# A change to a kernel

A Trainium2 kernel in raw Bass. Each change is traced through the code before it is run; then its result is given, and at the end why.

## The inputs

From the reference program:

~~~python
kernel_name = 'mk_cond_resid_d2_seqx_r2_36115d'
_drawn_inputs = setup_inputs
def setup_inputs(seed: int=0):
    np.random.seed(seed)
    _w = jnp.asarray
    def _rec_inputs():
        import jax
        import jax.numpy as jnp
        _rk = jax.random.key(seed)
        x = -7.109e-05 + 0.9999 * jax.random.normal(jax.random.fold_in(_rk, 1), (32, 128, 1024), jnp.float32)
        _lenS = 128 - jax.random.randint(jax.random.fold_in(_rk, 7), (32,), 0, max(1, 128 // 4) + 1, jnp.int32)
        _lenS2 = 128 - jax.random.randint(jax.random.fold_in(_rk, 8), (32,), 0, max(1, 128 // 4) + 1, jnp.int32)
        itok_B_1_198 = jax.random.randint(jax.random.fold_in(_rk, 11), (32,), 1, 199, jnp.int32)
        cond_1 = jax.random.uniform(jax.random.fold_in(_rk, 12), (32, 1), jnp.float32, 0.0, 1.37214)
        return (x, itok_B_1_198, cond_1)
    x, itok_B_1_198, cond_1 = _rec_inputs()
    def _L0_cond_setup():
        import jax, jax.numpy as jnp
        import numpy as np
        B, C, T = (128, 128, 1024)
        S, D = (200, 128)
        key = jax.random.key(seed)
        k1, k2, k3 = jax.random.split(key, 3)
        x = jax.random.normal(k1, (B, C, T), dtype=jnp.float32)
        conditions = jax.random.randint(k2, (B,), 0, S, dtype=jnp.int64)
        weights = jax.random.normal(k3, (S, C, D), dtype=jnp.float32) / jnp.sqrt(jnp.float32(C))
        return {'x': x, 'conditions': conditions, 'weights': weights}
    _L0_cond_all = _L0_cond_setup()
    _L0_cond_in = {k: v for k, v in _L0_cond_all.items() if k in ('weights',)}
    del _L0_cond_all
    def _L1_cond_setup():
        import jax, jax.numpy as jnp
        import numpy as np
        B, S, D_MODEL, NHEAD = (4, 1024, 1024, 16)
        HEAD_DIM = D_MODEL // NHEAD
        key = jax.random.key(seed)
        ks = jax.random.split(key, 6)
        scale = 1.0 / np.sqrt(D_MODEL)
        return {'hidden_states': jax.random.normal(ks[0], (B, S, D_MODEL), dtype=jnp.float32), 'attention_precision': jax.random.uniform(ks[1], (B, 1, 1), dtype=jnp.float32, minval=0.5, maxval=2.0), 'Wq': jax.random.normal(ks[2], (D_MODEL, D_MODEL), dtype=jnp.float32) * scale, 'Wk': jax.random.normal(ks[3], (D_MODEL, D_MODEL), dtype=jnp.float32) * scale, 'Wv': jax.random.normal(ks[4], (D_MODEL, D_MODEL), dtype=jnp.float32) * scale, 'Wo': jax.random.normal(ks[5], (D_MODEL, D_MODEL), dtype=jnp.float32) * scale}
    _L1_cond_all = _L1_cond_setup()
    _L1_cond_in = {k: v for k, v in _L1_cond_all.items() if k in ('Wq', 'Wk', 'Wv', 'Wo')}
    del _L1_cond_all
    return {'x': x, 'itok_B_1_198': itok_B_1_198, 'cond_1': cond_1, 'L0_cond_weights': _L0_cond_in['weights'], 'L1_cond_Wq': _L1_cond_in['Wq'], 'L1_cond_Wk': _L1_cond_in['Wk'], 'L1_cond_Wv': _L1_cond_in['Wv'], 'L1_cond_Wo': _L1_cond_in['Wo']}
def setup_inputs(seed=0):
    import zlib
    import numpy as np
    out = dict(_drawn_inputs(seed))
    spreads = {}
    factors = {}
    for name, (base, spread) in spreads.items():
        noise = np.random.default_rng([zlib.crc32(name.encode()), seed]).standard_normal(out[name].shape)
        drawn = base * np.exp(spread * noise) if base else spread * noise
        out[name] = jnp.asarray(drawn.astype(out[name].dtype))
    for name, factor in factors.items():
        out[name] = (out[name] * factor).astype(out[name].dtype)
    return out
~~~

## The kernel

This version passes the check below. Parts that the changes do not touch are left out, as marked.

~~~python
from contextlib import ExitStack
import numpy as np
import concourse.bass as bass
from concourse import mybir
B, S, D, H, HD = 32, 128, 1024, 16, 64
GB = 4
NG = B // GB
T = GB * S
DC = D // 128
NC = 4
NW = 200
NEG = -3.0e38
NGRP = 2 * NG
STEPS = 64
PAIR = 28
NP = B // 2
T_SEV = 64
T_ATT = T_SEV + PAIR * (NP - 2)
T_END = T_ATT + NGRP * STEPS
N_OUT = GB * 2
T_PAIR = T_END + N_OUT * DC
NPAIR = (NG - 1) * GB // 2
T_OUT = T_PAIR + NPAIR * PAIR
TICK = 4
T_START = -14
GROUP = (7, 0, 1, 2, 3, 4, 5, 6, 6, 7, 0, 1, 2, 3, 4, 5)
class At:
    def __init__(self):
        self.due = {}
    def put(self, t, item):
        self.due.setdefault(round(t * TICK), []).append(item)
    def __call__(self, tick):
        return self.due.get(tick, ())
def cond_attention(nc, x, idx, cond, w0, wq, wk, wv, wo, mask_d, ident_d, out):
    f32, f32r, i32 = mybir.dt.float32, mybir.dt.float32r, mybir.dt.int32
    ACT, ALU, AX = mybir.ActivationFunctionType, mybir.AluOpType, mybir.AxisListType.X
    pe, act, dve, pool, sp = nc.tensor, nc.scalar, nc.vector, nc.gpsimd, nc.sync
    x1_d = nc.dram_tensor("x1_scratch", [B, 128, D], f32).ap()
    xth_d = nc.dram_tensor("xth_scratch", [NG, 128, DC * T], f32).ap()
    xtl_d = nc.dram_tensor("xtl_scratch", [NG, 128, DC * T], f32).ap()
    v_d = nc.dram_tensor("v_scratch", [2, NG, 128, GB * 512], f32).ap()
    wh_d = nc.dram_tensor("wh_scratch", [4, 128, DC * 512], f32).ap()
    wl_d = nc.dram_tensor("wl_scratch", [4, 128, DC * 512], f32).ap()
    at_d = nc.dram_tensor("at_scratch", [NG, 128, DC * T], f32).ap()
    woh_d = nc.dram_tensor("woh_scratch", [8, 128, 4 * 512], f32).ap()
    wol_d = nc.dram_tensor("wol_scratch", [8, 128, 4 * 512], f32).ap()
    with ExitStack() as ctx:
        def sb(name, shape, dt=f32, where=ctx):
            return where.enter_context(nc.sbuf_tensor("t_" + name, shape, dt))
        def pb(name):
            return ctx.enter_context(nc.psum_tensor("p_" + name, [128, 512], f32))
        def sem(name):
            return ctx.enter_context(nc.semaphore(name))
        ident = sb("ident", [128, 128])
        mask = sb("mask", [128, 128])
        beta = sb("beta", [128, B])
        ix = sb("ix", [1, B], i32)
        ix2 = sb("ix2", [1, B], i32)
        st = sb("st", [128, 3, GB, 2])
        XH = [sb("XH0", [128, DC, T], f32r)]
        XL = [sb("XL0", [128, DC, T], f32r)]
        WSH, WSL = [None] * 7, [None] * 7
        def slot(n, where):
            WSH[n] = sb(f"WSH{n}", [128, 4, 512], f32r, where)
            WSL[n] = sb(f"WSL{n}", [128, 4, 512], f32r, where)
        with ExitStack() as early:
            for n in range(3):
                slot(n, early)
            with nc.sbuf_tensor("t_W0a", [128, DC, 512], f32) as tile:
                W0 = [tile]
            slot(3, early)
        WH, WL = [], []
        for n in range(2):
            WH.append(sb(f"WH{n}", [128, DC, 512], f32r))
            WL.append(sb(f"WL{n}", [128, DC, 512], f32r))
        with ExitStack() as early:
            slot(4, early)
            with nc.sbuf_tensor("t_W0b", [128, DC, 512], f32) as tile:
                W0.append(tile)
            slot(5, early)
        XH.append(sb("XH1", [128, DC, T], f32r))
        XL.append(sb("XL1", [128, DC, T], f32r))
        with ExitStack() as early:
            slot(6, early)
        with nc.sbuf_tensor("t_Y1", [128, DC, 256], f32) as tile:
            Y1 = tile
        with nc.sbuf_tensor("t_VV0", [128, GB, 8, 128], f32r) as tile:
            VV = [tile]
        VH = [sb("VH0", [128, GB, 512], f32r)]
        with nc.sbuf_tensor("t_R1", [128, 2, D], f32) as tile:
            R1 = tile
        VL = [sb("VL0", [128, GB, 512], f32r)]
        with ExitStack() as early:
            SH = sb("SH", [128, 4, 512], f32r, early)
            SL = sb("SL", [128, 4, 512], f32r, early)
        with ExitStack() as early:
            BH = sb("BH", [128, 4, 512], f32r, early)
            BL = sb("BL", [128, 4, 512], f32r, early)
        with nc.sbuf_tensor("t_VV1", [128, GB, 8, 128], f32r) as tile:
            VV.append(tile)
        VH.append(sb("VH1", [128, GB, 512], f32r))
        VL.append(sb("VL1", [128, GB, 512], f32r))
        with ExitStack() as early:
            XR = sb("XR", [128, DC, 256], f32, early)
            with nc.sbuf_tensor("t_TS1", [128, 4, 512], f32) as tile:
                TS = [None, tile]
            GA = sb("GA", [128, 3, 512], f32, early)
            SUM = sb("SUM", [128, 3, 512], f32, early)
            VR = sb("VR", [128, 4, 512], f32, early)
            with nc.sbuf_tensor("t_TS0", [128, 4, 512], f32) as tile:
                TS[0] = tile
            PR = [sb(f"PR{n}", [128, 512], f32, early) for n in range(2)]
            PRH = sb("PRH", [128, 512], f32r, early)
            TT = sb("TT", [128, 2, DC, 32], f32, early)
            XT = [sb(f"XT{n}", [128, D], f32, early) for n in range(3)]
            xh = [sb(f"xh{n}", [128, 512], f32r, early) for n in range(2)]
            xl = [sb(f"xl{n}", [128, 512], f32r, early) for n in range(2)]
            wr = [sb(f"wr{n}", [128, 128], f32, early) for n in range(4)]
            wh = sb("wh", [128, 128], f32r, early)
            wl = sb("wl", [128, 128], f32r, early)
        with nc.sbuf_tensor("t_VX", [128, GB, 512], f32) as tile:
            VX = tile
        WEH = sb("WEH", [128, 4, 512], f32r)
        with nc.sbuf_tensor("t_TB", [128, 4, 8, 32], f32) as tile:
            TB = tile
            with nc.sbuf_tensor("t_PT2", [128, GB, 256], f32) as tile:
                PT2 = tile
        WEL = sb("WEL", [128, 4, 512], f32r)
        PT = sb("PT", [128, GB, 256])
        xr = [sb(f"xr{n}", [128, D]) for n in range(2)]
        PP = sb("PP", [128, GB, 2, 128])
        with nc.sbuf_tensor("t_LATE", [128, 4, 512], f32) as tile:
            LATE = tile
        KH = sb("KH", [128, GB, 256], f32r)
        KL = sb("KL", [128, GB, 256], f32r)
        QH = sb("QH", [128, T], f32r)
        QL = sb("QL", [128, T], f32r)
        with nc.sbuf_tensor("t_PS", [128, 8, 2, 128], f32r) as tile:
            PS = tile
        PTH = sb("PTH", [128, GB, 256], f32r)
        PTL = sb("PTL", [128, GB, 256], f32r)
        AT = sb("AT", [128, 2, 2, 128])
        AC = sb("AC", [128, 2, 2, 128])
        with nc.sbuf_tensor("t_WR", [128, 2, 512], f32) as tile:
            WR = tile
        OH = sb("OH", [128, 512], f32r)
        OL = sb("OL", [128, 512], f32r)
        PJ = [pb(f"PJ{n}") for n in range(3)]
        SC = [pb("SC0"), pb("SC1")]
        PV2 = ctx.enter_context(nc.psum_tensor("p_PV", [128, 2, 512], f32))
        PV = [PV2[:, 0, :], PV2[:, 1, :]]
        LP = pb("LP")
        pe_q, pe_k, pe_v, pe_o = sem("q_block"), sem("k_block"), sem("v_block"), sem("o_block")
        pe_sc, pe_pv = sem("scores"), sem("values")
        pe_a, pe_b = sem("l0_product"), sem("l0_turned")
        act_w, dve_w = sem("w_high"), sem("w_low")
        act_q, dve_q = sem("q_high"), sem("q_low")
        act_k, dve_k = sem("k_high"), sem("k_low")
        act_v, act_vh, pool_vl = sem("v_out"), sem("v_high"), sem("v_low")
        pool_wi, act_wh, pool_wl = sem("l0_w_plus"), sem("l0_w_high"), sem("l0_w_low")
        act_xh, dve_xl, pool_xl, act_x1 = sem("l0_x_high"), sem("l0_x_low_dve"), sem("l0_x_low_pool"), sem("l0_x1")
        act_X, act_XR, dve_X, dve_XR = sem("x_high"), sem("x_raw"), sem("x_low"), sem("x_raw_rest")
        dve_T, act_T, dve_TL, l_T = sem("wv_sum"), sem("wv_sum_high"), sem("wv_sum_low"), [sem(f"load_wv{n}") for n in range(2)]
        pool_Z, act_S, dve_S = sem("x_sum"), sem("x_sum_high"), sem("x_sum_low")
        dve_tt = sem("x1_turned")
        pe_P, act_r, dve_g = sem("v_product"), sem("v_first_product"), sem("v_gathered")
        act_p, dve_p, s_p = sem("qk_high"), sem("qk_low"), sem("store_qk")
        l_p = [sem(f"load_qk{n}") for n in range(2)]
        l_W = [[sem(f"load_wq_wk{n}_{part}") for part in range(3)] for n in range(4)]
        l_W1 = sem("load_first_columns")
        act_Y, pool_Y = sem("y_high"), sem("y_low")
        dve_s, dve_m, act_e, dve_r = sem("masked"), sem("row_max"), sem("exp"), sem("row_recip")
        pool_n, dve_t = sem("normed"), sem("p_turned")
        act_pt, pool_pt, l_P = sem("pt_high"), sem("pt_low"), sem("load_pt")
        act_c, dve_M, pool_at = sem("at_other_rows"), sem("at_own_rows"), sem("at_out")
        dve_out = sem("out_row")
        dve_ix, dve_beta, pool_z = sem("index"), sem("beta"), sem("zeroed")
        l_ix, l_ident, l_mask, l_cond = sem("load_ix"), sem("load_ident"), sem("load_mask"), sem("load_cond")
        l_x = [sem(f"load_x{n}") for n in range(4)]
        l_w0 = [sem(f"load_w0_{n}") for n in range(4)]
        l_wv = [sem(f"load_wv_chunk{n}") for n in range(12)]
        l_XH = [sem(f"load_xh{n}") for n in range(2)]
        l_XL = [sem(f"load_xl{n}") for n in range(2)]
        l_V = [sem(f"load_v{n}") for n in range(2)]
        l_y = sem("load_y")
        l_x1 = [sem(f"load_x1_{n}") for n in range(4)]
        s_x1 = [sem(f"store_x1_{n}") for n in range(4)]
        s_xt = [sem(f"store_xt{n}") for n in range(2)]
        s_V = [sem(f"store_v{n}") for n in range(4)]
        s_at = [sem(f"store_at{k}") for k in range(2)]
        s_out = [sem(f"store_out{n}") for n in range(4)]
        l_rows = [sem(f"load_wo_rows{n}") for n in range(4)]
        pool_T = sem("wo_sum")
        act_O, dve_O, s_O = sem("wo_high"), sem("wo_low"), sem("store_wo")
        l_O = [sem(f"load_wo{n}") for n in range(8)]
        l_yp = [sem(f"load_pair{n}") for n in range(2)]
        l_xp = [sem(f"load_pair_x1_{n}") for n in range(2)]
        s_op = [sem(f"store_pair{n}") for n in range(2)]
        pool_S, act_A, dve_A = sem("pair_sum"), sem("pair_high"), sem("pair_low")
        pe_R, act_f, dve_c, pool_x = sem("product"), sem("first_product"), sem("gathered"), sem("x1_plus")
        step_at, sc_at, pv_at = At(), At(), At()
        mask_at, exp_at, recip_at, norm_at, turn_at, move_at, half_at, ptl_at, other_at, own_at, at_at = (At() for _ in range(11))
        q_ev, ql_ev, kh_ev, kl_ev, v_ev, v_store, v_split = (At() for _ in range(7))
        w_high, w_low = At(), At()
        l0_load, l0_w, l0_wi, l0_wh, l0_wl, l0_xh, l0_xl, l0_a, l0_x1, l0_b, l0_X, l0_XL = (At() for _ in range(12))
        l0_turn, l0_move, x_high, x_low = (At() for _ in range(4))
        X_store, X_load, V_load, y_load, y_high, y_low = (At() for _ in range(6))
        order, bank_of, before = [], {}, {}
        def block(kind, item):
            bank_of[kind, item] = len(order) % 3
            before[kind, item] = order[-3] if len(order) >= 3 else None
            order.append((kind, item))
        for n in range(2 * GB):
            block("v", n)
            for d in range(DC):
                step_at.put(8 * n + d, ("v", n, d))
            v_ev.put(8 * n + 8, n)
            v_store.put(8 * n + 9, n)
        for d in range(DC):
            w_high.put((-8.5, -7.75, -6, -2.75, -0.5, 0.5, 1.5, 2.5)[d], d)
            w_low.put((-7.5, -6.5, -5, -2, 0.5, 1.5, 2.5, 3.5)[d], d)
            w_high.put(4 + 2.75 * d, 8 + d)
            w_low.put(4.75 + 2.75 * d, 8 + d)
        def turned_by_dve(bb):
            return bb >= 6 and bb % 2 == 0
        def plan_l0(bb, p):
            l0_wi.put(p - 2, bb)
            l0_wh.put(p - (0.5 if bb == 1 else 1), bb)
            l0_wl.put(p - (0.25 if bb == 1 else 0.5), bb)
            for h in range(2):
                q = p + h
                l0_xh.put(q - 0.25 if not h else q - 1, (bb, h))
                l0_xl.put(q, (bb, h))
                l0_a.put(q + 3, (bb, h))
                l0_x1.put(q + 3.75, (bb, h))
                l0_b.put(q + 5, (bb, h))
                l0_X.put(q + 5.75, (bb, h))
                l0_XL.put(q + 6.75, (bb, h))
        def plan_l0_pair(bb, p):
            l0_load.put(p - (22 if bb == GB else 24), bb)
            l0_w.put(p - 32, bb)
            l0_wi.put(p - 13, bb)
            l0_wh.put(p - 9.75, bb)
            l0_wl.put(p - 9, bb)
            for h in range(2):
                q = p + 3 * h
                l0_xh.put(p + (-12, -9.5)[h], (bb, h))
                l0_xl.put(p + (-11, -8.5)[h], (bb, h))
                l0_a.put(q, (bb, h))
                l0_x1.put(q + 0.75, (bb, h))
                if turned_by_dve(bb):
                    l0_turn.put(p + (4.25, 7.5)[h], (bb, h))
                    l0_move.put(p + (5.5, 8.5)[h], (bb, h))
                    x_high.put(p + 10 + 0.75 * h, (bb, h))
                    x_low.put(p + 11 + 0.75 * h, (bb, h))
                else:
                    l0_b.put(q + 5, (bb, h))
                    l0_X.put(q + (6.5, 5.75)[h], (bb, h))
                    l0_XL.put(q + (8.25, 6.75)[h], (bb, h))
        l0_wi.put(-8, 0)
        l0_wh.put(-6.5, 0)
        l0_wl.put(-6, 0)
        for h in range(2):
            l0_xh.put(-10 + h, (0, h))
            l0_xl.put(-9.5 + h, (0, h))
            l0_a.put(-5.5 + h, (0, h))
            l0_x1.put(-4 + h, (0, h))
            l0_b.put(-3 + h, (0, h))
            l0_X.put(-2 + 0.75 * h, (0, h))
            l0_XL.put(-1.5 + h, (0, h))
        for b in range(1, GB):
            plan_l0(b, 8 * b - 9)
        for p in range(2, NP):
            t = T_SEV + PAIR * (p - 2)
            plan_l0_pair(2 * p, t - 30)
            plan_l0_pair(2 * p + 1, t - 16)
        T_load, T_add, T_high, T_low = At(), At(), At(), At()
        Z_add, S_high, S_low, r_at, g_at, P_at = (At() for _ in range(6))
        for c in range(4):
            T_load.put((10, 13, 30, 39)[c], c)
            for i in range(4):
                t = (24, 33, 42, 51)[c] + i
                T_add.put(t, (c, i))
                T_high.put(t + 1, (c, i))
                T_low.put(t + 2, (c, i))
        for p in range(2, NP):
            t = T_SEV + PAIR * (p - 2)
            X_store.put(t - 4, p)
            for i in range(4):
                Z_add.put(t + (-4.5, -3, -1.25, 0.25)[i], (p, i))
                S_high.put(t + (-1.25, 6, 9.5, 13.5)[i], (p, i))
                S_low.put(t + (-0.25, 7, 10.5, 14.5)[i], (p, i))
            for i in range(7):
                for d in range(4):
                    P_at.put(t + 4 * i + d, (p, i, d))
            r_at.put(t + 4.25, p)
            for i, d in enumerate((8, 16, 20, 24, 28)):
                g_at.put(t + d + 0.25, (p, i))
            for i, d in enumerate((12, 21, 25, 29)):
                n = 2 * GB + 4 * (p - 2) + i
                if i == 0:
                    v_ev.put(t + d + 0.25, n)
                v_store.put(t + d + 1.25, n)
        for p in range(2):
            X_store.put((27, 48)[p], p)
        def quiet(cell):
            return T_ATT + 16 * cell + 21 + 9.5
        p_load, p_split, W_load = At(), At(), At()
        for m in range(16):
            t = T_SEV + PAIR * (2 + m // 2) + (10.5, 23.25)[m % 2]
            p_load.put(t - 9, m)
            p_split.put(t, m)
        for m in range(16, 32):
            p_load.put(quiet(1) - 22 + 11 * (m - 16) if m < 18 else quiet(m - 16) + 2.5, m)
            p_split.put(quiet(m - 14), m)
        for t, item in ((-19.75, (0, 0)), (-11.75, (1, 0)), (-10.5, (0, 1)), (-4, (1, 1)), (3, (0, 2)), (10, (1, 2))):
            W_load.put(T_ATT + t, item)
        for j in range(NGRP):
            t0 = T_ATT + STEPS * j
            for c in range(NC):
                n = 4 * j + c
                for i, kind in enumerate("qk"):
                    block(kind, n)
                    for d in range(DC):
                        step_at.put(t0 + 16 * c + 8 * i + d, (kind, n, d))
                done = t0 + 16 * c + 8
                late = 2.5 if n else 0
                q_ev.put(done + late, n)
                ql_ev.put(done + late + 1, n)
                done += 8
                kh_ev.put(done + 0.25, n)
                kl_ev.put(done + 1, n)
                a = done + 5
                for u in range(GB):
                    k = u // 2
                    sc_at.put(a + k, GB * n + u)
                    mask_at.put(a + 1 + 2 * k, GB * n + u)
                    exp_at.put(a + (2, 3, 4, 5)[u], GB * n + u)
                move_at.put(a + 10, n)
                for k in range(2):
                    P = 2 * n + k
                    recip_at.put(a + 4 + 2 * k, P)
                    norm_at.put(a + 4.25 + 2 * k, P)
                    turn_at.put(a + 7.5 + 1.5 * k, P)
                    last = n == 4 * NGRP - 1
                    half_at.put(a + (20 if last else 25.25) + 0.5 * k, P)
                    ptl_at.put(a + (20.75 if last else 26) + 1.5 * k, P)
                    v = a + (27.25 + 3.25 * k if last else 29 + 4.5 * k)
                    own = v + (1.75 if n >= 4 * NGRP - 2 else (1.75, 8.5)[k])
                    for z in range(2):
                        pv_at.put(v, 2 * P + z)
                    other_at.put(v + 0.75, P)
                    own_at.put(own, P)
                    at_at.put(own + 1.25, P)
            if j and j != NG:
                for i in range(8):
                    X_load.put(t0 - STEPS + ((25.5, 41.5)[i // 4] if j in (1, NG + 1) else (9.5, 25.5, 41.5)[i // 3]), (j, i))
            for k in range(2):
                V_load.put(t0 + ((-11, 2.75)[k] if j == 0 else -38.5 + 16 * k if j == NG else -6.5), (j, k))
            for u in range(GB):
                v_split.put(t0 + ((17, 19, 27.75, 28.75)[u] if j == 0 else 3.75 + u + 14 * (u // 2)), (j, u))
        t = T_ATT + STEPS * (NG - 1)
        for d, item in ((41.5, (2, 1)), (41.5, (2, 0)), (57.5, (3, 1)), (57.5, (2, 2)), (73.5, (3, 2)), (73.5, (3, 0))):
            W_load.put(t + d, item)
        W1_load = At()
        for n in range(2):
            W1_load.put(t + 9.5 + 16 * n, n)
        for b in range(GB):
            t = T_END + (-70.5, -54.5, -38.5, -22.5)[b]
            y_load.put(t, b)
            y_high.put(t + (11.75 if b == 0 else 10), b)
            y_low.put(t + 12.75, b)
        turns = [(b, half) for half in (1, 0) for b in range(GB)]
        x1_load = At()
        for o in range(N_OUT):
            x1_load.put(T_END + ((-4, -4, 8, 10)[o] if o < 4 else 8 * o - 20), o)
        O_PLACE = (0, 1, 2, 3, 0, 1, 3, 2)
        O_load, O_add, O_split, O_fetch = At(), At(), At(), At()
        def O_cell(m):
            return quiet(18 + m if m < 10 else 26 + m)
        for c in range(4):
            for place, k in ((0, 6), (1, 5), (3, 7), (2, 7)):
                O_load.put(O_cell(8 * (c - 1) + k) + 2 if c else quiet(17) + 3, (c, place))
            for k in range(8):
                O_split.put(O_cell(8 * c + k), (c, k))
                if k >= 4:
                    O_add.put(O_cell(8 * c + k) - 6, (c, k))
        for k, high, low in ((3, -38.5, -54.5), (1, -22.5, -22.5), (0, -6.5, -6.5), (5, 8, 8), (2, 9.5, 9.5),
                             (6, 26.5, 26.5), (4, 38.5, 38.5), (7, 46, 46)):
            O_fetch.put(T_END + high, (k, 0))
            O_fetch.put(T_END + low, (k, 1))
        yp_load, xp_load, S_add, A_high, A_low, R_at, f_at, c_at, x_at, o_store = (At() for _ in range(10))
        for q in range(NPAIR):
            t = T_PAIR + PAIR * q
            early = t - PAIR
            yp_load.put(T_END + (24, 24.25)[q] if q < 2 else t - PAIR - 8, q)
            xp_load.put(t + 5 if q == 0 else t - PAIR + 8, q)
            for i in range(4):
                S_add.put(early + (1, 3, 7, 12)[i], (q, i))
            for i in range(7):
                A_high.put(early + (1, 2, 3, 5.5, 6.5, 10, 15)[i], (q, i))
                A_low.put(early + (2, 3, 4, 6.5, 7.5, 11, 16.5)[i], (q, i))
                R_at.put(t + 4 * i, (q, i))
            f_at.put(t + 4.25, q)
            for i, d in enumerate((8, 12, 16, 20, 24, 28)):
                c_at.put(t + d + 0.25, (q, i))
                if i in (1, 3, 4, 5):
                    o_store.put(t + d + 1, (q, i))
            for i, d in enumerate((11, 13, 17.5) if q == 0 else (5, 10, 17.5)):
                x_at.put(t + d, (q, i))
        for o in range(N_OUT):
            block("o", o)
        def four(tile):
            return tile.rearrange("p (k s) -> p k s", k=4)
        def x_slot(bb):
            return 3 if bb == 3 else bb % 3
        def x_tile(bb):
            if bb == 3:
                return XR[:, 0:4, :].rearrange("p d s -> p (d s)")
            return XT[x_slot(bb)][:]
        def x_uses(bb):
            return sum(x_slot(k) == x_slot(bb) for k in range(bb + 1))
        def x_prior(bb):
            return max((k for k in range(bb) if x_slot(k) == x_slot(bb)), default=None)
        def x1_stores(z):
            return sum(x_slot(k) == z for k in range(B))
        XHP, XLP = ([t[:].rearrange("p d t -> p (d t)").rearrange("p (b d t) -> p b d t", b=2, d=DC) for t in ts] for ts in (XH, XL))
        def x_place(tile, bb, chunks):
            return tile[0][:, bb % GB // 2, chunks, bb % 2 * 128:bb % 2 * 128 + 128]
        def x_chunk(tile, z, d):
            return tile[z][:, :, d, :]
        opening_banks = [LP, PV[1], SC[1], PV[0], SC[0]]
        def l0_bank(bb, h):
            return opening_banks[(2 * bb + h) % 5] if bb < GB else (LP, PV[1])[h]
        def l0_bank_before(bb, h):
            i = 2 * bb + h
            if bb < GB:
                return i - 4 if i >= 5 else 0
            return 2 * GB if bb == GB else i - 1
        def wv_load(wi):
            return wi if wi < DC else DC + (wi - DC) // 2
        def wv_tile(wi):
            half, d = divmod(wi, DC)
            k, d = divmod(d, 4)
            high, low = ((WSH[(0, 2)[k]], WSL[(0, 2)[k]]) if half == 0 else (BH, BL) if k == 0 else (WSH[6], WSL[6]))
            return high[:, d, :], low[:, d, :]
        def raw_wv(c):
            return [TS[c % 2][:, n, :] for n in range(4)]
        T_PLACE = (0, 1, 3, 2)
        T_SLOT = (4, 3, 1, 5)
        def raw_x(p, b, k):
            return XR[:, 4 * k:4 * k + 4, b * 128:(b + 1) * 128]
        ACT_MOVES = ((0, 1, 2, 3, 4, 5, 6, 7), (0, 1, 2, 3, 4, 5, 6, 7))
        def moves(bb, h, engine):
            return [(i, 2 * h + k) for i in range(4) for k in range(2) if ((i + 4 * k) in ACT_MOVES[h]) == (engine is act)]
        def raw_done(engine, bb, h):
            n = 0
            for k in range(GB, bb + 1):
                if not turned_by_dve(k):
                    n += 1
                else:
                    for g in range(h + 1 if k == bb else 2):
                        n += len(moves(k, g, engine))
            return n
        def half_turns(bb, h):
            return sum(turned_by_dve(k) for k in range(bb)) * 2 + h + 1
        def products_turned(bb, h):
            return sum(not turned_by_dve(k) for k in range(bb)) * 2 + h + 1
        def move_to(bb, i, j):
            b = bb % 2
            return XR[32 * j:32 * j + 32, :, 128 * b + 32 * i:128 * b + 32 * i + 32]
        def move_from(i, j):
            return TT[32 * i:32 * i + 32, j % 2]
        def wait_moved(engine, bb, h):
            engine.wait_ge(act_XR, raw_done(act, bb, h))
            engine.wait_ge(dve_XR, raw_done(dve, bb, h))
        def wait_x_free(engine, bb):
            p, b = divmod(bb, 2)
            k = p - 2
            if b == 0:
                engine.wait_ge(pool_Z, 4 * (k - 1) + 4)
            else:
                engine.wait_ge(pool_Z, 4 * (k - 1) + 1)
                engine.wait_ge(dve_S, 4 * (k - 1) + 2)
            if turned_by_dve(bb - 2):
                engine.wait_ge(dve_X, 2 * (bb - 2) + 2)
        def x_sum(i):
            return (four(SUM[:, 0, :]), four(SUM[:, 1, :]), raw_x(0, 1, 0), four(SUM[:, 2, :]))[i]
        S_ORDER = (1, 2, 0, 3)
        def v_operand(p, i):
            if i in (0, 2, 5):
                k, b = {0: (0, 0), 2: (1, 0), 5: (1, 1)}[i]
                return tuple(x_place(t, 2 * p + b, slice(4 * k, 4 * k + 4)) for t in (XHP, XLP))
            s = S_ORDER[{1: 0, 3: 1, 4: 2, 6: 3}[i]]
            return four(SH[:, s, :]), four(SL[:, s, :])
        def v_bank(p, i):
            which = (0, 1, 0, 1, 2, 1, 2)[i]
            return (SC[0], SC[1], PV[0])[which] if p % 2 else PJ[which]
        def v_piece(n):
            if n < 2 * GB:
                return n % GB, n // GB
            p, i = divmod(n - 2 * GB, 4)
            b, half = ((0, 0), (1, 1), (1, 0), (0, 1))[i]
            return 2 * (p + 2) + b, half
        def v_slot(n):
            return VR[:, n % 4, :]
        def w_columns(tile):
            return tile[:].rearrange("p d e -> p (d e)").rearrange("p (c d e) -> p c d e", c=NC, d=DC)
        def first_columns(tile, n):
            flat = tile[0][:].rearrange("p d t -> p (d t)")
            return flat[:, 1024 * n:1024 * n + 1024].rearrange("p (d e) -> p d e", d=DC)
        def x_at_(j):
            return j % 2 if j < NG else (j + 1) % 2
        OPERAND = (0, 4, 1, 5, 3, 2, 6)
        def batches(q):
            b0 = GB * GROUP[NG + 1 + q // 2] + 2 * (q % 2)
            return b0, b0 + 1
        def operand(q, i):
            if q % 2:
                halves = XH[1][:, i, :], XL[1][:, i, :]
            elif i < 4:
                halves = VH[1][:, i, :], VL[1][:, i, :]
            elif i < 6:
                halves = tuple(t[:, 2 * (i - 4):2 * (i - 4) + 2, :].rearrange("p u s -> p (u s)") for t in (PTH, PTL))
            else:
                halves = QH[:], QL[:]
            return tuple(four(h) for h in halves)
        def turned(n):
            return TB[:] if n < 58 else WR[:].rearrange("p a (b c) -> p (a b) c", b=2).rearrange("p j (u q) -> p j u q", u=8)
        def p_tile(n):
            return PT if n % 2 == 0 else PT2 if n < 58 else xr[1][:].rearrange("p (i q) -> p i q", i=4)
        def v_high(tile, u):
            return tile[:, u].rearrange("p (a b) (c e) -> p a (b c) e", b=2, c=2)[:, :, 0:4:3, :]
        def v_low(tile, u):
            return tile[:, u].rearrange("p (a b) (c e) -> p a (b c) e", b=2, c=2)[:, :, 1:3, :]
        def by_heads(rows):
            return rows.rearrange("p (a b e) -> p a b e", a=4, b=2)
        def p_half(P, low):
            u = 4 * (P % 2)
            return PS[:, u:u + 4, low, :].rearrange("p u (i q) -> p u i q", i=4)
        def p_raw(P):
            u = 4 * (P % 2)
            return p_tile(P // 2)[:].rearrange("p i (u q) -> p u i q", u=8)[:, u:u + 4]
        def at_tile(P):
            if P < 2 * (4 * NGRP - 1):
                return AT[:, P % 2]
            return LATE[:, P % 2, 0:256].rearrange("p (u q) -> p u q", u=2)
        def w_sum(i):
            return wo_tile((0, 6, 2, 5, 4, 7, 3)[i])
        def p_bank(q, i):
            which = (0, 1, 0, 1, 2, 1, 2)[i]
            return PJ[which] if q % 2 else (LP, SC[0], SC[1])[which]
        def y_half(q, k):
            if q % 2:
                return Y1[:, 4 * k:4 * k + 4, :].rearrange("p d (b s) -> p d b s", b=2)
            return (PP[:].rearrange("p u h k -> p (u h k)"), PT[:].rearrange("p u k -> p (u k)"))[k].rearrange("p (d b s) -> p d b s", d=4, b=2)
        def sums(i):
            return (WR[:, 0, :], WR[:, 1, :], None, AC[:].rearrange("p k u s -> p (k u s)"))[i].rearrange("p (d s) -> p d s", d=4)
        def raw_operand(q, i):
            if i < 3:
                b, k = ((0, 0), (0, 1), (1, 1))[i]
                return y_half(q, k)[:, :, b, :]
            if i == 5:
                return y_half(q, 0)[:, :, 1, :]
            return sums(i - 3)
        def x1_half(q, b, half):
            tile = R1[:, b, :] if q % 2 else xr[b][:]
            return tile[:, half * 512:(half + 1) * 512]
        def out_tile(o):
            return LATE[:, o % 4, :] if o % 4 >= 2 else xr[0][:, 512 * (o % 2):512 * (o % 2) + 512]
        def wo_rows(place):
            return xr[place // 2][:, 512 * (place % 2):512 * (place % 2) + 512]
        def wo_tile(k):
            tiles, half = {0: ((WH[0], WL[0]), 0), 1: ((VH[0], VL[0]), 0), 2: ((WH[0], WL[0]), 1), 3: ((WEH, WEL), 0),
                           4: ((WH[1], WL[1]), 0), 5: ((XH[0], XL[0]), 0), 6: ((WH[1], WL[1]), 1), 7: ((XH[0], XL[0]), 1)}[k]
            return tuple(t[:, 4 * half:4 * half + 4, :] for t in tiles)
        def wo_half(k, low):
            return wo_tile(k)[low].bitcast(f32).rearrange("p d e -> p (d e)")
        def qk_piece(m):
            if m < 16:
                return PR[m % 2][:], PRH[:], PR[m % 2][:].bitcast(f32r)
            return xr[m % 2][:, 0:512], OH[:], OL[:]
        def y_piece(y):
            return xr[0][:].rearrange("p (d s) -> p d s", d=DC)
        def loads_of(j):
            return sum(x_at_(k) == x_at_(j) for k in range(1, j + 1) if k != NG)
        def pe_wait_bank(kind, item):
            old = before[kind, item]
            if old is None:
                return
            kind, i = old
            if kind == "q":
                pe.wait_ge(dve_q, i + 1)
            elif kind == "k":
                pe.wait_ge(dve_k, 2 * i + 2)
            elif kind == "v":
                pe.wait_ge(act_v, i + 1)
            else:
                pe.wait_ge(dve_out, i + 1)
        def three(bank, lh, ll, rh, rl, first, last, goes_on=False):
            pe.matmul(bank, lh, rh, start=first, stop=False, skip_group_check=goes_on)
            pe.matmul(bank, lh, rl, start=False, stop=False, skip_group_check=goes_on)
            return pe.matmul(bank, ll, rh, start=False, stop=last, skip_group_check=goes_on)
        def pe_plain_v(n, d):
            half, b = divmod(n, GB)
            if d == 0:
                pe_wait_bank("v", n)
            if b == 0:
                pe.wait_ge(dve_w, 8 * half + d + 1)
            if half == 0 and d % 4 == 0:
                pe.wait_ge(dve_X, 2 * b + d // 4 + 1)
            wh_, wl_ = wv_tile(8 * half + d)
            mm = three(PJ[bank_of["v", n]][:], x_place(XHP, b, d), x_place(XLP, b, d), wh_, wl_, d == 0, d == DC - 1)
            if d == DC - 1:
                mm.then_inc(pe_v, 1)
        def pe_step(kind, item, d):
            if kind == "v":
                pe_plain_v(item, d)
                return
            j, c = divmod(item, NC)
            n = 0 if kind == "q" else 1
            if d == 0:
                pe_wait_bank(kind, item)
                if item == 0 and kind == "q":
                    pe.wait_ge(act_v, 2 * GB + NP - 3)
                    pe.wait_ge(dve_g, 5 * (NP - 3))
                if j == 0 and c < 3:
                    pe.wait_ge(l_W[n][c], 32)
                elif j == NG and c == 0:
                    pe.wait_ge(l_W1, 64)
                elif j == NG and c < 3:
                    pe.wait_ge(l_W[2 + n][c], 32)
                elif j == NG + 1 and c == 0:
                    pe.wait_ge(l_W[2 + n][0], 32)
                if kind == "q" and c == 0 and j and j != NG:
                    pe.wait_ge(l_XH[x_at_(j)], 64 * loads_of(j))
                    pe.wait_ge(l_XL[x_at_(j)], 64 * loads_of(j))
            if item == 4 * NG:
                lh, ll = first_columns(XH, n)[:, d, :], first_columns(XL, n)[:, d, :]
            else:
                lh, ll = w_columns(WH[n])[:, c, d, :], w_columns(WL[n])[:, c, d, :]
            z = x_at_(j)
            mm = three(PJ[bank_of[kind, item]][:], lh, ll, x_chunk(XHP, z, d), x_chunk(XLP, z, d), d == 0, d == DC - 1)
            if d == DC - 1 and kind == "q":
                mm.then_inc(pe_q, 1)
            elif d == DC - 1:
                mm.then_inc(pe_k, 1)
        def pe_v_wait(p, i):
            k = p - 2
            if i in (0, 2, 5):
                pe.wait_ge(dve_X, 4 * p + {0: 1, 2: 2, 5: 4}[i])
            else:
                pe.wait_ge(dve_S, 4 * k + {1: 1, 3: 2, 4: 3, 6: 4}[i])
# ... lines 654 to 666 left out
        def pe_v_step(p, i, d):
            if d == 0:
                pe_v_wait(p, i)
            lh, ll = v_operand(p, i)
            mm = three(v_bank(p, i)[:], lh[:, d], ll[:, d], WSH[i][:, d, :], WSL[i][:, d, :], i in (0, 1, 4) and d == 0, d == 3, i in (2, 3, 5, 6))
            if d == 3:
                mm.then_inc(pe_P, 1)
        def pe_scores(U):
            n, u = divmod(U, GB)
            cols = slice(u * 128, (u + 1) * 128)
            if u == 0:
                pe.wait_ge(dve_k, 2 * n + 2)
            if U == 0:
                pe.wait_ge(act_v, 2 * GB + NP - 2)
                pe.wait_ge(dve_g, 5 * (NP - 2))
            z = u // 2
            three(SC[z][:, 256 * (u % 2):256 * (u % 2) + 256], QH[:, cols], QL[:, cols], KH[:, u, :], KL[:, u, :], True, True).then_inc(pe_sc, 1)
        def pe_values(U):
            n, u, z = U // GB, U % GB, U % 2
            j, c = divmod(n, NC)
            P = U // 2
# ... lines 688 to 715 left out
        def pe_l0_b(bb, h):
            bank = l0_bank(bb, h)
            pe.wait_ge(act_x1, 2 * bb + h + 1)
            if bb == 0 and h == 0:
                pe.wait_ge(l_ident, 16)
            for k in range(4):
                tt = h * 4 + k
                mm = pe.transpose(bank[:, k * 128:(k + 1) * 128], x_tile(bb)[:, tt * 128:(tt + 1) * 128], ident[:])
            mm.then_inc(pe_b, 1)
# ... lines 725 to 760 left out
        def pe_zeros(n):
            pe.wait_ge(pool_z, 1)
            for _ in range(n):
                pe.matmul(PJ[2][:], PRH[:, 0:128], PRH[:], start=True, stop=True)
# ... lines 765 to 786 left out
        def act_x_halves(bb, h):
            act.wait_ge(l_x[x_slot(bb)], 16 * x_uses(bb))
            if bb:
                act.wait_ge(pe_a, 2 * bb + h - 1)
            act.activation(xh[h][:], x_tile(bb)[:, h * 512:(h + 1) * 512], ACT.Copy).then_inc(act_xh, 1)
# ... lines 792 to 811 left out
        def act_x_high(bb, h):
            p, b = divmod(bb, 2)
            k = p - 2
            if h == 0:
                wait_moved(act, bb, 1)
            if p == 3:
                act.wait_ge(pe_v, GB + bb % GB + 1)
            else:
                act.wait_ge(pe_P, 7 * (k - 2) + (3, 6)[b])
            if h == 0 and b == 0:
                act.wait_ge(s_xt[p % 2], 32 * (p // 2))
            act.activation(x_place(XHP, bb, slice(h * 4, h * 4 + 4)), raw_x(p, b, h), ACT.Copy).then_inc(act_X, 1)
        def act_sum_high(p, i):
            k, s = p - 2, S_ORDER[i]
            act.wait_ge(pool_Z, 4 * k + s + 1)
            if k == 0:
                act.wait_ge(pe_v, 8)
            else:
                act.wait_ge(pe_P, 7 * (k - 1) + (1, 3, 4, 6)[i] + 1)
            act.activation(four(SH[:, s, :]), x_sum(s), ACT.Copy).then_inc(act_S, 1)
        def act_v_out(n):
            if n < 2 * GB:
                bank = PJ[bank_of["v", n]]
                act.wait_ge(pe_v, n + 1)
            else:
                k = (n - 2 * GB) // 4
                bank = v_bank(k + 2, 0)
                act.wait_ge(pe_P, 7 * k + 3)
            if n >= 4:
                act.wait_ge(s_V[n % 4], 16 * (n // 4))
            act.activation(v_slot(n), bank[:], ACT.Copy).then_inc(act_v, 1)
        def act_load_wo(k, low):
            act.wait_ge(pe_k, 64)
            act.dma_start(wo_half(k, low), (woh_d, wol_d)[low][k]).then_inc(l_O[k], 16)
        def act_program():
            for tick in range(T_START * TICK, (T_OUT + 4) * TICK):
# ... lines 848 to 865 left out
                for bb, h in l0_X(tick):
                    act_X_half(bb, h)
                for bb, h in l0_move(tick):
                    act.wait_ge(dve_tt, half_turns(bb, h))
                    if h == 0:
                        wait_x_free(act, bb)
                    for i, j in moves(bb, h, act):
                        act.activation(move_to(bb, i, j), move_from(i, j), ACT.Copy).then_inc(act_XR, 1)
                for bb, h in x_high(tick):
                    act_x_high(bb, h)
                for p, i in S_high(tick):
# ... lines 877 to 974 left out
        def dve_turn(P):
            n, k = divmod(P, 2)
            dve.wait_ge(pool_n, P + 1)
            if n == 0:
                dve.wait_ge(dve_g, 5 * (NP - 2))
            elif n == 58:
                dve.wait_ge(s_O, 32 * 32)
            elif k == 0:
                dve.wait_ge(l_P, 160 * n)
            pp = PP[:, 2 * k:2 * k + 2].rearrange("p u h (j c) -> p j (u h) c", j=4)
            dve.transpose(turned(n)[:, :, 4 * k:4 * k + 4, :], pp).then_inc(dve_t, 1)
# ... lines 986 to 1019 left out
        def dve_program():
# ... lines 1021 to 1026 left out
            for tick in range(T_START * TICK, (T_OUT + 4) * TICK):
# ... lines 1028 to 1037 left out
                for bb, h in l0_XL(tick):
                    dve_X_half(bb, h)
                for bb, h in l0_turn(tick):
                    dve.wait_ge(act_x1, 2 * bb + 2)
                    n = half_turns(bb, h)
# ... lines 1043 to 1047 left out
                    dve.transpose(TT[:], half).then_inc(dve_tt, 1)
                for bb, h in l0_move(tick):
                    dve.wait_ge(dve_tt, half_turns(bb, h))
                    if h == 0:
                        wait_x_free(dve, bb)
                    for i, j in moves(bb, h, dve):
                        dve.tensor_copy(move_to(bb, i, j), move_from(i, j)).then_inc(dve_XR, 1)
                for bb, h in x_low(tick):
                    p, b = divmod(bb, 2)
                    dve.wait_ge(act_X, 2 * bb + h + 1)
# ... lines 1058 to 1270 left out
        def sp_load_x(bb):
            old = x_prior(bb)
            if old is not None:
                if turned_by_dve(old):
                    sp.wait_ge(dve_tt, half_turns(old, 1))
                else:
                    sp.wait_ge(pe_b, products_turned(old, 1))
                sp.wait_ge(s_x1[x_slot(bb)], 16 * (x_uses(bb) - 1))
            sp.dma_start(x_tile(bb), x[bb]).then_inc(l_x[x_slot(bb)], 16)
        def sp_load_w0(bb):
            z = bb % 4
            if bb == 0:
                sp.wait_ge(dve_ix, 3)
            if bb >= 4:
                sp.wait_ge(pool_wl, bb - 3)
            r = sp.value_load(ix2[0:1, bb:bb + 1], min_val=0, max_val=NW - 1)
            sp.dma_start(wr[z][:], w0[bass.ds(r, 1), :, :].rearrange("o c d -> (o c) d")).then_inc(l_w0[z], 16)
        def sp_load_wv(wi):
            half, d = divmod(wi, DC)
            sp.dma_start(W0[half][:, d, :], wv[d * 128:(d + 1) * 128, half * 512:(half + 1) * 512]).then_inc(l_wv[wv_load(wi)], 16)
        def sp_load_sums(c):
            if c >= 2:
                sp.wait_ge(dve_TL, 4 * (c - 1))
            for place in range(4):
                r0, c0 = 512 * (place // 2) + 128 * c, 512 * (place % 2)
                sp.dma_start(raw_wv(c)[place], wv[r0:r0 + 128, c0:c0 + 512]).then_inc(l_T[c % 2], 16)
        def sp_store_X(p):
            g, b = divmod(p, 2)
            sp.wait_ge(dve_X, 4 * p + 4)
            for tile, to in ((XHP, xth_d), (XLP, xtl_d)):
                src = tile[0][:, b].bitcast(f32).rearrange("p d t -> p (d t)")
                sp.dma_start(to[g][:, 2048 * b:2048 * b + 2048], src).then_inc(s_xt[b], 16)
        def sp_store_v(n):
            bb, half = v_piece(n)
            g, b = divmod(bb, GB)
            k, i = divmod(n - 2 * GB, 4)
            if n < 2 * GB:
                sp.wait_ge(act_v, n + 1)
            elif i == 0:
                sp.wait_ge(act_v, 2 * GB + k + 1)
            else:
                sp.wait_ge(dve_g, 5 * k + i + 2)
            sp.dma_start(v_d[half][g][:, b * 512:(b + 1) * 512], v_slot(n)).then_inc(s_V[n % 4], 16)
# ... lines 1314 to 1326 left out
        def sp_store_qk(m):
            raw, high, low = qk_piece(m)
            to = [t[m // 8].rearrange("p (c d e) -> p c d e", c=NC, d=DC)[:, :, m % 8, :] for t in (wh_d, wl_d)]
            sp.wait_ge(act_p, m + 1)
            sp.dma_start(to[0], high.bitcast(f32).rearrange("p (c e) -> p c e", c=NC)).then_inc(s_p, 16)
            sp.wait_ge(dve_p, m + 1)
            sp.dma_start(to[1], low.bitcast(f32).rearrange("p (c e) -> p c e", c=NC)).then_inc(s_p, 16)
        def qk_half(n, low, cells):
            return (wh_d, wl_d)[low][n][:, 1024 * cells.start:1024 * cells.stop]
        def sp_load_W(n, part):
            cells = (slice(0, 1), slice(1, 2), slice(2, 4))[part]
            for low in range(2):
                if n == 0 and low == 0 and part == 0:
                    sp.wait_ge(s_p, 32 * 16)
                if n < 2 and part == 0:
                    sp.wait_ge(pe_P, 7 * (NP - 3) + 2 * n + low + 1)
                if n >= 2 and low == 0:
                    sp.wait_ge((pe_q, pe_k)[n - 2], 4 * NG - (3, 2, 0)[part])
                to = w_columns((WH, WL)[low][n % 2])[:, cells].bitcast(f32).rearrange("p c d e -> p (c d e)")
                sp.dma_start(to, qk_half(n, low, cells)).then_inc(l_W[n][part], 16)
        def sp_load_W1(n):
            if n == 0:
                sp.wait_ge(s_p, 32 * 32)
                sp.wait_ge(pe_k, 4 * (NG - 1))
            for low in range(2):
                to = first_columns((XH, XL)[low], n).bitcast(f32).rearrange("p d e -> p (d e)")
                sp.dma_start(to, qk_half(2 + n, low, slice(0, 1))).then_inc(l_W1, 16)
# ... lines 1354 to 1366 left out
        def sp_load_V(j, k):
            if j == 0:
                sp.wait_ge(dve_S, 4 * (NP - 2))
                for n in range(4):
                    sp.wait_ge(s_V[n], 16 * (15 + k))
            else:
                sp.wait_ge(pool_vl, GB * j)
            cols = slice(1024 * k, 1024 * k + 1024)
            sp.dma_start(VX[:, 2 * k:2 * k + 2, :].rearrange("p u e -> p (u e)"), v_d[j // NG][GROUP[j]][:, cols]).then_inc(l_V[k], 16)
        def sp_load_x1(o):
            b, half = turns[o]
            if o < 4:
                sp.wait_ge(pool_Y, GB)
                for z in range(3):
                    sp.wait_ge(s_x1[z], 16 * x1_stores(z))
                if o >= 2:
                    sp.wait_ge(pe_sc, GB * 64)
            else:
                sp.wait_ge(s_out[o % 4], 16)
            sp.dma_start(out_tile(o), x1_d[GROUP[NG] * GB + b][:, half * 512:(half + 1) * 512]).then_inc(l_x1[o % 4], 16)
        def sp_wait_at(rounds):
            for k in range(2):
                sp.wait_ge(s_at[k], 16 * NC * rounds)
        def sp_move_p(n):
            sp.wait_ge(dve_t, 2 * n + 2)
            if n == 0:
                sp.wait_ge(pool_z, 5)
            elif n >= 2:
                sp.wait_ge(pool_pt, 2 * n - 2)
            if n == 59:
                sp.wait_ge(pool_z, 6)
            for i in range(4):
                for j in range(i + 1):
                    src = turned(n)[32 * i:32 * i + 32, j].rearrange("a u q -> a (u q)")
                    sp.dma_start(p_tile(n)[32 * j:32 * j + 32, i, :], src).then_inc(l_P, 16)
        def sp_load_y(y):
            if y == 0:
                sp.wait_ge(dve_O, 32)
                sp_wait_at(NG + 1)
            else:
                sp.wait_ge(pool_Y, y)
            src = at_d[GROUP[NG]].rearrange("p (d t) -> p d t", d=DC)[:, :, y * 128:(y + 1) * 128]
            sp.dma_start(y_piece(y), src).then_inc(l_y, 16)
        def sp_load_wo_rows(c, place):
            if c == 0 and place == 0:
                sp.wait_ge(dve_p, 32)
            elif c:
                sp.wait_ge(dve_O, 8 * (c - 1) + (5, 6, 8, 7)[place])
                if place in (0, 3):
                    sp.wait_ge(pool_T, 4 * (c - 1) + (3 if place == 0 else 4))
            r0, c0 = 512 * (place // 2) + 128 * c, 512 * (place % 2)
            sp.dma_start(wo_rows(place), wo[r0:r0 + 128, c0:c0 + 512]).then_inc(l_rows[place], 16)
        def sp_store_wo(c, k):
            m, cols = 8 * c + k, slice(c * 512, (c + 1) * 512)
            sp.wait_ge(act_O, m + 1)
            sp.dma_start(woh_d[k][:, cols], OH[:].bitcast(f32)).then_inc(s_O, 16)
            sp.wait_ge(dve_O, m + 1)
            sp.dma_start(wol_d[k][:, cols], OL[:].bitcast(f32)).then_inc(s_O, 16)
        def sp_load_wo(k, low):
            if k == 3 and low:
                sp.wait_ge(s_O, 32 * 32)
                sp.wait_ge(pool_pt, 2 * 58)
            elif k == 3:
                sp.wait_ge(pool_vl, GB * NGRP)
            if k == 1:
                sp.wait_ge(pe_pv, 16 * (NGRP - 1))
            elif k in (0, 2):
                sp.wait_ge(pe_q, 64)
            sp.dma_start(wo_half(k, low), (woh_d, wol_d)[low][k]).then_inc(l_O[k], 16)
# ... lines 1436 to 1449 left out
        def sp_load_pair_x1(q):
            if q == 0:
                for n in range(4):
                    sp.wait_ge(s_out[n], 16 * 2)
            elif q == 1:
                sp.wait_ge(pe_o, GB)
            else:
                sp.wait_ge(s_op[q % 2], 64 * (q // 2))
            for k, bb in enumerate(batches(q)):
                tile = R1[:, k, :] if q % 2 else xr[k][:]
                sp.dma_start(tile, x1_d[bb]).then_inc(l_xp[q % 2], 16)
# ... lines 1461 to 1551 left out
_OUT = ((B, S, D), "float32")
def kernel(x, itok_B_1_198, cond_1, L0_cond_weights, L1_cond_Wq, L1_cond_Wk, L1_cond_Wv, L1_cond_Wo):
# ... lines 1554 to 1570 left out
    args = [nc.dram_tensor(n, a.shape, mybir.dt.from_np(a.dtype), kind="ExternalInput").ap() for n, a in arrays.items()]
    out = nc.dram_tensor("out", _OUT[0], mybir.dt.from_np(np.dtype(_OUT[1])), kind="ExternalOutput").ap()
# ... lines 1573 to 1576 left out
~~~

## The check

Each version is built for the chip and then run in the instruction-level simulator with its race detector on. The run must end, and the outputs must be finite and agree with the reference within bounds. A version can fail by a data race, a semaphore race, a deadlock, NaN or inf, wrong values, a read of memory that it has not written, or a refusal by the build. The simulator fills memory that was never written with NaN and refuses most reads of bytes that still belong to an earlier tile.

## Change 1, to the kernel above

~~~diff
--- before.py
+++ after.py
@@ -249,10 +249,10 @@
                 l0_a.put(q, (bb, h))
                 l0_x1.put(q + 0.75, (bb, h))
                 if turned_by_dve(bb):
-                    l0_turn.put(p + (4.25, 7.5)[h], (bb, h))
-                    l0_move.put(p + (5.5, 8.5)[h], (bb, h))
-                    x_high.put(p + 10 + 0.75 * h, (bb, h))
-                    x_low.put(p + 11 + 0.75 * h, (bb, h))
+                    l0_turn.put(p + (10.5, 16.5)[h], (bb, h))
+                    l0_move.put(p + (11.5, 17.5)[h], (bb, h))
+                    x_high.put(p + 22 + 0.75 * h, (bb, h))
+                    x_low.put(p + 23 + 0.75 * h, (bb, h))
                 else:
                     l0_b.put(q + 5, (bb, h))
                     l0_X.put(q + (6.5, 5.75)[h], (bb, h))
~~~

### Trace

1. The single hunk, in `plan_l0_pair`, retimes batches where `turned_by_dve(bb)` holds (even, 6 to 30). `l0_turn` goes from p+4.25/7.5 to p+10.5/16.5, `l0_move` from p+5.5/8.5 to p+11.5/17.5, `x_high` from p+10/10.75 to p+22/22.75, and `x_low` from p+11/11.75 to p+23/23.75. It touches XT, TT, XR, XH, XL and the increments of dve_tt, act_XR, act_X and dve_X. No wait, shape or tile changes.

2. Ticks for pair p, with t = 64+28(p-2). The even batch has base t-30 and the odd batch t-16. Turns are now at t-19.5 and t-13.5, and moves at t-18.5 and t-12.5. `x_high` is at t-8 and t-7.25 (before: t-20, t-19.25), and `x_low` at t-7 and t-6.25 (before: t-19, t-18.25). The odd batch stays: `l0_a` t-16 and t-13, `l0_b` t-11 and t-8, `l0_X` t-9.5 and t-7.25, `l0_XL` t-7.75 and t-6.25.

3. Is TT overwritten early? Each move still falls between its turn and the next one. ACT and DVE both wait `dve_tt >= half_turns(bb, h)`. The middle of `dve_turn`'s l0 counterpart is left out, but this order is unchanged, so nothing new appears.

4. Can the x load starve? A load for old+3 comes at t-12 and waits `dve_tt >= half_turns(old, 1)`, which DVE reaches at t-13.5. That order closes it.

5. Do raw counts hold? Even moves end at t-12.5, before odd `l0_X` at t-9.5. `wait_moved(act, bb, 1)` therefore still counts the even moves first in act_XR.

6. Do act_X and dve_X still count in batch order? `x_low` waits `act_X >= 2 * bb + h + 1`, and PE waits `dve_X >= 4*p + {0: 1, 2: 2, 5: 4}`. Both assume even0, even1, odd0, odd1. In `act_program`, `l0_X` is printed before `x_high`, so ACT now issues odd0 (t-9.5), even0 (t-8), odd1, even1 (both t-7.25). DVE issues odd0, even0, odd1, even1. The order is broken from p=3.

7. What does that do to the PE reads? At t, `v_operand(p, 0)` reads even chunks 0 to 3 after `dve_X >= 4*p + 1`. The first increment past 4p is now odd0, so XL of even0 may still be unwritten by `x_low` at t-7. For i=2, the preceding i=1 waits on dve_S, whose `S_low` at t-0.25 follows both x_low operations on DVE, which covers it. For i=0 no printed wait covers the last pair, p=15, since no later batch follows on PE. This is a possible data race on XL, if execution reaches it.

8. Does the odd product get its bank? `l0_bank` gives LP and PV[1] to both batches of a pair. `l0_bank_before(bb, h)` returns i-1, one count per half over all batches. The odd0 product with bb=7 has i=14 and asks for 13, which is even0 of batch 6. `pe_l0_a` is left out, so the semaphore is not shown. The count must cover the last reader of the bank for PE-turned batches as well. There `act_X_half`/`dve_X_half` come after `pe_b`, and act_x1 alone would leave those later transposed readings uncovered. The helper makes no distinction for DVE-turned batches, so the count fits dve_X (or act_X).

9. Follow that at p=3, t=92. PE at 76 wants dve_X 13, while batches 0 to 5 give 12. Before the change, `x_low(6, 0)` at 73 supplied the 13th. Now the first later increment is `l0_XL(7, 0)` at 84.25, ahead of `x_low(6, 0)` at 85. It needs batch 7's transposes, which PE issues only after the blocked product. ACT likewise stands at `l0_X(7, 0)` at 82.5, which needs `pe_b` of batch 7, before `x_high(6, 0)` at 84. With act_X the same ring forms. PE waits for DVE/ACT, and they wait for PE; the Trainium skill's hang page names an unsatisfiable set of waits as such a hang.

10. Is the high-half store protected? In `act_x_high`, `act.wait_ge(s_xt[p % 2], ...)` stands only at h=0, b=0, now after odd0's XH write at t-9.5. `act_X_half` is left out, so a second race against `sp_store_X` stays open.

11. Weighing: the ring of step 9 would arise at batch 7 on every schedule. It rests on the bank count matching act_X or dve_X, which the helper's uniform i-1 supports but unseen `pe_l0_a` would confirm. If that wait uses act_x1 instead, the step 7 race on XL takes over. The forecast is a deadlock, with a data race next in likelihood.

Verdict before the run: it deadlocks (chance of passing: 4 in 100).

### Result

The version failed with a data race.

~~~text
RaceCondition: Single-core race (core 0)
READ(t_XH0) without proper synchronization with prior op WRITE(t_XH0) which is Activation instruction #122, but this READ is only synchronized with Activation instructions through #121.
Prior Instruction I-8622 : ACT Activation wait:S[store_xt1]>=32 out=[dt.float32r@t_XH0_set+2048:[[4096, 128], [256, 4], [1, 128]]] in=[dt.float32@t_XR_set:[[2048, 128], [256, 4], [1, 128]], 0, 1, 0] func=ActivationFunctionType.Copy  update:S[x_high]++1
Current Instruction I-4552 : DVE TensorTensor wait:S[x_high]>=13 out=[dt.float32r@t_XL0_set+2048:[[4096, 128], [256, 4], [1, 128]]] in=[dt.float32@t_XR_set:[[2048, 128], [256, 4], [1, 128]], dt.float32@t_XH0_set+2048:[[4096, 128], [256, 4], [1, 128]]] op=AluOpType.subtract  update:S[x_low]++1
~~~

## Trying a fix

Step 6 found it. The 13 that DVE waits for on `x_high` is met by batch 7's first half, an earlier Activation, while batch 6's XH0 write is #122. Even counts must come first again: `x_high` before p+20.5, `x_low` before p+22.25, both after the last move.

~~~diff
--- before.py
+++ after.py
@@ -252,6 +252,6 @@
                     l0_turn.put(p + (10.5, 16.5)[h], (bb, h))
                     l0_move.put(p + (11.5, 17.5)[h], (bb, h))
-                    x_high.put(p + 22 + 0.75 * h, (bb, h))
-                    x_low.put(p + 23 + 0.75 * h, (bb, h))
+                    x_high.put(p + 18.5 + 0.75 * h, (bb, h))
+                    x_low.put(p + 19.5 + 0.75 * h, (bb, h))
                 else:
                     l0_b.put(q + 5, (bb, h))
~~~

Both halves of the even batch now raise `act_X` and `dve_X` before the odd batch, so every printed count and the `s_xt` wait fit again; turns and moves stay late. The left-out bank wait of `pe_l0_a` is the risk: if it counts `dve_X`, PE at t-16 would wait for `x_low` at t-10.5 and deadlock. The failing run passing batch 7's conversion makes that unlikely. Chance of passing: 77 in 100.

The patched version passed the check.

The run confirms that the patch cures the fault; the patched version was not run on a chip. Late turns and moves stay, and `x_high` and `x_low` give up 3.5 of their 12 added steps. The message names no batch. That the 13th increment belongs to batch 7 follows from the printed schedule and counts: batches 0 to 5 give 12, and batch 6's own first XH write is #122. The line of `act_X_half` that raises `act_X` is left out. A count per batch parity, with every wait on it adapted, would free the counts from this order; it was not tried, and the place of the `s_xt` wait would still have to be checked.

## Why change 1 failed

The deciding rule, from code and message, is that a wait for a count covers a producer through its own increment only if the count cannot be reached without that increment. The wait of `x_low` needs batch order for this; the `4 * p + 4` of `sp_store_X` holds in either order within a pair. Before the change the even batch's `x_high` stood at t-20 and t-19.25, well ahead of the odd batch's `l0_X` at t-9.5, which kept the counts in batch order.

A chip would be harmed too: the Trainium skill's overview says engines run in parallel and are ordered only by semaphores, so the subtraction can read stale XH.

The trace in hindsight. Step 6 found the cause, odd0 before even0 on `act_X`, and even quoted `x_low`'s wait. No step then applied count 13 to that wait. Step 7 followed only PE's `dve_X` reads and narrowed the danger to the last pair without a line to show it.

Steps 8 and 9 went wrong. From `l0_bank_before` returning i-1 they inferred that the bank wait is on `act_X` or `dve_X`, and step 11 forecast a deadlock from it. Step 11's fallback, the step 7 race on XL, was not the reported race either: that one is `x_low`'s read of XH0 on DVE. The same count fits `act_x1`, whose ticks are unchanged, so a number alone did not pick the semaphore. The message speaks against the ring: the 13th increment came from an earlier Activation than `x_high(6, 0)`, so batch 7 was not held behind batch 6.

Step 10 has the order right: batch 7's high half came before the `s_xt` wait of `act_x_high` at h = 0, b = 0. Whether that is a second race stays open, because `act_X_half` is left out and may wait on `s_xt` itself. The patched version does not have this order, since `x_high(6, 0)` again precedes batch 7's high half on ACT.

To carry over. When retiming moves one producer of a shared counting semaphore past another, recompute which increment satisfies every wait on that count, starting with the same item's next stage on the other engine, before building a deadlock on a wait whose semaphore is not printed.
